# A change to a kernel

A Trainium2 kernel in raw Bass. Each change is traced through the code before it is run; then its result is given, and at the end why.

## The inputs

From the reference program:

~~~python
kernel_name = 'mk_adaln_d1_jaxref_r8_61d2ea'
~~~

The reference program's inputs, by name, type and shape:

~~~text
L0_attn_x: float32 [4, 512, 128]
L0_attn_Wd_q_w: float32 [128, 64]
L0_attn_Wd_q_b: float32 [64]
L0_attn_Wu_q_w: float32 [64, 128]
L0_attn_Wu_q_b: float32 [128]
L0_attn_Wq_r_w: float32 [64, 128]
L0_attn_Wq_r_b: float32 [128]
L0_attn_Wk_r_w: float32 [128, 128]
L0_attn_Wk_r_b: float32 [128]
L0_attn_Wd_kv_w: float32 [128, 64]
L0_attn_Wd_kv_b: float32 [64]
L0_attn_Wu_k_w: float32 [64, 128]
L0_attn_Wu_k_b: float32 [128]
L0_attn_Wu_v_w: float32 [64, 128]
L0_attn_Wu_v_b: float32 [128]
L0_attn_Wo_w: float32 [128, 128]
L0_attn_Wo_b: float32 [128]
L0_ffn_Wg: float32 [128, 8]
L0_ffn_W1: float32 [8, 128, 512]
L0_ffn_b1: float32 [8, 512]
L0_ffn_W2: float32 [8, 512, 128]
L0_ffn_b2: float32 [8, 128]
L0_c: float32 [4, 128]
L0_wmod: float32 [128, 768]
~~~

## The kernel

This version passes the check below. Parts that the changes do not touch are left out, as marked.

~~~python
import numpy as np
import concourse.bass as bass
from concourse import mybir
from contextlib import ExitStack
NB, L, D = 4, 512, 128
NT = NB * L
NH, HD = 16, 8
DC = 64
TC = L // 128
NS = NB * NH // 4
NE, FF, CAP = 8, 512, 2
TOP = NT * CAP // NE
FC = FF // 128
SC = TOP // 128
SCALE = 1.0 / 12.0
EPS = 1e-5
PART_Q = [0, 0, 0, 1, 1, 2]
PART_K = [1, 0, 2, 0, 1, 0]
PR = 8 * len(PART_Q)
HW = D + NE + D
ROUNDS = 15
CHUNKS, SLOT_BANK = ((0, 2), (2, NE)), (2, 6)
M_GA, M_SB, M_CB, M_GB = range(4)
def build(nc, t, out):
    fp32, bf16, fp16, i32 = mybir.dt.float32, mybir.dt.bfloat16, mybir.dt.float16, mybir.dt.int32
    ACT = mybir.ActivationFunctionType
    ALU = mybir.AluOpType
    AX = mybir.AxisListType
    ds = bass.ds
    qs_dram = nc.dram_tensor("q_parts", [NB, len(PART_Q), 2, HD, 8, L], bf16, kind="Internal").ap()
    ks_dram = nc.dram_tensor("k_parts", [NB, len(PART_Q), 2, HD, 8, L], bf16, kind="Internal").ap()
    rows_dram = nc.dram_tensor("rows", [NT, HW], fp32, kind="Internal").ap()
    ctx = ExitStack()
    with ctx:
        def sb(name, shape, dt=fp32):
            return ctx.enter_context(nc.sbuf_tensor(name, shape, dt))
        def sem(name):
            return ctx.enter_context(nc.semaphore(name))
        X = sb("X", [128, NB * TC, D])
# ... lines 40 to 63 left out
        MQ, EK = (sb(n, [128, 2, 2, L], bf16) for n in ("MQ", "EK"))
        MK, EQ = (sb(n, [128, 2, 2, 2, L], bf16) for n in ("MK", "EQ"))
# ... lines 66 to 69 left out
        PT = big[:, :].rearrange("p (u j c q) -> p u j c q", u=2, j=4, c=TC)
        VA = sb("VA", [128, 2, TC, 4, 32])
# ... lines 72 to 74 left out
        def carve():
            at = [0]
            def view(*shape, dt=fp32):
                n = int(np.prod(shape)) * (4 if dt in (fp32, i32) else 2) // 4
                v = big[:, at[0]:at[0] + n]
                at[0] += n
                assert at[0] <= 2 * 4 * TC * L
                v = v if dt == fp32 else v.bitcast(dt)
                names = "abcd"[:len(shape)]
                return v.rearrange(f"p ({' '.join(names)}) -> p {' '.join(names)}", **dict(zip(names, shape)))
            return view
        view = carve()
# ... lines 87 to 91 left out
        def flat(buf, letters):
            axes = " ".join(letters)
            return buf[:].rearrange(f"p {axes} -> p ({axes})")
# ... lines 95 to 99 left out
        rw = sb("rw", [128, NB * TC, D + NE])
# ... lines 101 to 103 left out
        ge = sb("ge", [128, NB * TC * NE])
        stat2, mv2 = sb("stat2", [128, NB * TC, 6]), sb("mv2", [128, NB * TC, 2])
        var2, rstd2 = sb("var2", [128, NB * TC]), sb("rstd2", [128, NB * TC])
        view = carve()
        NSEG = 128 // NE
        sv, junk, gt, eq, ep, sel, pp = (view(128) for _ in range(7))
        cnt3, cnt_gt = (view(4, dt=fp16)[:, 0:w] for w in (3, 1))
        reach3, ge3 = view(3), view(3, 128)
        reached, lim, lim1 = (view(1) for _ in range(3))
        cand3, base, found = view(3, dt=i32), view(1, dt=i32), view(1, dt=i32)
        posi, posa, posb = (view(128, dt=i32) for _ in range(3))
        posa_h, posb_h = view(128, dt=fp16), view(128, dt=fp16)
        one_a, one_b = view(128, 16, dt=fp16), view(128, 32, dt=fp16)
        slots = view(NE * 32)
        assert NSEG * 128 == NT
        ex = sb("ex", [128, 2, SC, HW])
        w1s, w2s = sb("w1s", [D, 2, FF]), sb("w2s", [128, 2, FC, D])
        view = carve()
        exT, hid, yb, gg, ys = view(2, TOP), view(2, FC, TOP), view(2, SC, D), view(2, SC, D), view(2, SC, D)
        idx = sb("idx", [128, NE, SC], i32)
        b1c, b2r = sb("b1c", [128, NE, FC]), sb("b2r", [128, NE, D])
        same_e, lower = sb("same_e", [128, 128], fp16), sb("lower", [128, 128])
        scale_t, cand_t = sb("scale_t", [128, ROUNDS]), sb("cand_t", [128, ROUNDS + 1, 3], i32)
        iota32, tok16 = sb("iota32", [128, 32], fp16), sb("tok16", [128, NSEG], fp16)
        ones = sb("ones", [128, 128])
        ps = ctx.enter_context(nc.psum_tensor("ps", [128, 8, 512], fp32))
        l_x = [sem(f"l_x{b}") for b in range(NB)]
        l_id, l_w, l_tab, l_c = sem("l_id"), sem("l_w"), sem("l_tab"), sem("l_c")
        s_silu, s_mod, s_modc, s_modr = sem("s_silu"), sem("s_mod"), sem("s_modc"), sem("s_modr")
        s_stat, s_ln = sem("s_stat"), sem("s_ln")
        s_const = sem("s_const")
        s_rstd, s_xn = sem("s_rstd"), sem("s_xn")
        s_T, s_hT, s_CT, s_ct, s_V, s_vd = (sem(n) for n in ("s_T", "s_hT", "s_CT", "s_ct", "s_V", "s_vd"))
        s_held = sem("s_held")
# ... lines 138 to 153 left out
        s_st2, s_v2, s_r2, s_xn2, s_xm2, s_h2 = (
            sem(n) for n in ("s_st2", "s_v2", "s_r2", "s_xn2", "s_xm2", "s_h2"))
        s_h2t, s_h2e, s_lg, s_gl, s_ge, s_g1, s_g = (
            sem(n) for n in ("s_h2t", "s_h2e", "s_lg", "s_gl", "s_ge", "s_g1", "s_g"))
        w_out, w_row = sem("w_out"), sem("w_row")
        w_gb = sem("w_gb")
        l_top = sem("l_top")
        s_cnt, s_tot, s_cand, s_sig, s_sel, s_selp, s_tk = (
            sem(n) for n in ("s_cnt", "s_tot", "s_cand", "s_sig", "s_sel", "s_selp", "s_tk"))
        s_one_ab, s_slot, s_idx, s_ones = sem("s_one_ab"), sem("s_slot"), sem("s_idx"), sem("s_ones")
        l_w1 = [sem(f"l_w1_{u}") for u in range(2)]
        l_w2 = [sem(f"l_w2_{u}") for u in range(2)]
        g_in = [sem(f"g_in{u}") for u in range(2)]
        w_sc = [sem(f"w_sc{u}") for u in range(2)]
        s_gt, s_gx, s_gg, s_up, s_gelu, s_dn, s_yb, s_yo = (
            sem(n) for n in ("s_gt", "s_gx", "s_gg", "s_up", "s_gelu", "s_dn", "s_yb", "s_yo"))
        block = ctx.enter_context(nc.Block())
        @block.sync
        def _(sp):
# ... lines 173 to 182 left out
            sp.dma_start(sin_t[:], t["sin"]).then_inc(l_tab, 16)
            sp.dma_start(bv_row[:], t["brow"][0:1, :].to_broadcast([128, D])).then_inc(l_tab, 16)
            sp.dma_start(bo_row[:], t["brow"][1:2, :].to_broadcast([128, D])).then_inc(l_tab, 16)
            sp.dma_start(wo[:], t["wo"]).then_inc(l_tab, 16)
            sp.dma_start(wg[:], t["wg"]).then_inc(l_tab, 16)
            for dst, src in ((b1c, "b1c"), (same_e, "same_e"), (lower, "lower"), (scale_t, "scale_t"), (cand_t, "cand_t"),
                             (iota32, "iota32"), (tok16, "tok16")):
                sp.dma_start(dst[:], t[src]).then_inc(l_top, 16)
            sp.dma_start(b2r[:], t["b2"].unsqueeze(0).to_broadcast([128, NE, D])).then_inc(l_top, 16)
            def store_parts(b, u):
                for buf, dram, order, done, w in ((kp, ks_dram, PART_K, s_kl, w_k),
                                                  (qp, qs_dram, PART_Q, s_ql, w_q)):
                    sp.wait_ge(done, b + 1)
                    places = dram[b].rearrange("j a d h t -> (a d h) j t")
                    for p in range(3):
                        at = [j for j in range(len(order)) if order[j] == p]
                        step = at[1] - at[0] if len(at) > 1 else 1
                        sp.dma_start(
                            places[:, at[0]:at[-1] + 1:step, :],
                            buf[:, u, p, :].unsqueeze(1).to_broadcast([128, len(at), L])).then_inc(w[u], 16)
            def load_group(s, kbuf, qbuf, slot, done):
                for buf, part in ((kbuf, ks_dram), (qbuf, qs_dram)):
                    for half in range(2):
                        if isinstance(s, int):
                            src = part[s // 4:s // 4 + 1, :, half, :, 2 * (s % 4):2 * (s % 4) + 2, :]
                        else:
                            src = part[ds(s // 4, 1), :, half, :, ds((s % 4) * 2, 2), :]
                        rows = slice(64 * half, 64 * half + PR)
                        sp.dma_start(buf[rows, slot, half] if buf in (MK, EQ) else buf[rows, slot],
                                     src.rearrange("o j d i t -> (o j) d (i t)")).then_inc(done, 16)
            def load_max(s, slot):
                sp.wait_ge(s_parts, s + 1)
                for half in range(2):
                    for p in range(3):
                        r = 64 * half + PR + p
                        sp.dma_start(EQ[r:r + 1, slot, half].rearrange("p i q -> p (i q)"),
                                     mxp[8 * half:8 * half + 8, slot, p, :]).then_inc(l_e[slot], 16)
            def step(s, u, more_max=True, more=True):
                if more_max:
                    sp.wait_ge(s_mx, 8 * (s + 2))
                    load_group(s + 3, MK, MQ, 1 - u, l_m[1 - u])
                if more:
                    if not (isinstance(s, int) and s == 0):
                        sp.wait_ge(s_sc, 16 * s)
                    load_group(s + 1, EK, EQ, 1 - u, l_e[1 - u])
                    load_max(s + 1, 1 - u)
# ... lines 229 to 252 left out
            sp.wait_ge(s_gate, 2)
            for b in range(NB):
                sp.dma_start(
                    rows_dram[b * L:(b + 1) * L, D + NE:HW].rearrange("(c p) d -> p c d", p=128),
                    modrow[:, b:b + 1, M_GB * D:(M_GB + 1) * D].to_broadcast([128, TC, D])).then_inc(w_gb, 16)
            for b in range(NB):
                sp.wait_ge(s_x2, b + 1)
                sp.dma_start(out[b].rearrange("(c p) d -> p c d", p=128),
                             x2[:, b * TC:(b + 1) * TC, :]).then_inc(w_out, 16)
            sp.wait_ge(s_g, NB)
            sp.dma_start(rows_dram[:, 0:D + NE].rearrange("(n p) d -> p n d", p=128), rw[:]).then_inc(w_row, 16)
            def load_expert(e, u):
                if isinstance(e, int):
                    a, b = t["w1"][e], t["w2"][e]
                else:
                    a = t["w1"][ds(e, 1)].rearrange("o h f -> (o h) f")
                    b = t["w2"][ds(e, 1)].rearrange("o f h -> (o f) h")
                    sp.wait_ge(s_up, (e - 1) * FC)
                sp.dma_start(w1s[:, u, :], a).then_inc(l_w1[u], 16)
                if not isinstance(e, int):
                    sp.wait_ge(s_dn, e - 1)
                sp.dma_start(w2s[:, u, :, :], b.rearrange("(c p) h -> p c h", p=128)).then_inc(l_w2[u], 16)
# ... lines 275 to 280 left out
        def _(pool):
            for s_ in (s_kt, s_qt, s_kf, s_u, s_qad, s_qf):
                pool.sem_inc(s_, 1)
            for s_ in (*w_k, *w_q):
                pool.sem_inc(s_, 16)
            nc.gpsimd.memset(mhalf[:], -0.5).then_inc(s_const, 1)
            pool.wait_ge(s_const, 1)
            for b in range(NB):
                t4 = slice(b * TC, (b + 1) * TC)
                pool.wait_ge(s_ln, b + 1)
                nc.gpsimd.tensor_tensor(rstd[:, t4], var[:, t4], mhalf[:, t4], ALU.pow).then_inc(s_rstd, 1)
            nc.gpsimd.memset(EK[:], 1.0).then_inc(s_one, 1)
            for buf in (MQ, MK, EQ):
                nc.gpsimd.memset(buf[:], 0.0).then_inc(s_one, 1)
            nc.gpsimd.memset(VA[:], 0.0).then_inc(s_prep, 1)
            pool.wait_ge(s_prep, 1)
            nc.gpsimd.memset(VA[:, :, :, :, HD:HD + 1], 1.0).then_inc(s_prep, 1)
            nc.gpsimd.memset(ones[:], 1.0).then_inc(s_ones, 1)
            nc.gpsimd.memset(wg_wide[:], 0.0).then_inc(s_prep, 1)
            pool.wait_ge(s_prep, 3)
            pool.wait_ge(l_tab, 96)
            nc.gpsimd.tensor_copy(wg_wide[:, 15:143].rearrange("p (e s) -> p e s", e=NE)[:, :, 0:1],
                                  wg[:].unsqueeze(2)).then_inc(s_prep, 1)
            with pool.Fori(0, NB // 2) as it:
                for u in range(2):
                    b = it * 2 + u
                    pool.wait_ge(s_qt, b + 2)
                    nc.gpsimd.tensor_tensor(qad[:], qcs[:], qss[:], ALU.add).then_inc(s_qad, 1)
                    pool.wait_ge(s_qad, b + 2)
                    pool.wait_ge(s_u, b + 2)
                    nc.gpsimd.tensor_tensor(qf[:], qad[:], qu[:], ALU.add).then_inc(s_qf, 1)
                    pool.wait_ge(s_qf, b + 2)
                    pool.wait_ge(s_qh, b + 1)
                    nc.gpsimd.tensor_tensor(qr[:], qf[:], qp[:, u, 0, :], ALU.subtract).then_inc(s_qr, 1)
                    pool.wait_ge(s_qm, b + 1)
                    nc.gpsimd.tensor_tensor(qp[:, u, 2, :], qr[:], qp[:, u, 1, :], ALU.subtract).then_inc(s_ql, 1)
            pool.wait_ge(s_prep, 2)
            def values(s, u):
                if not (isinstance(s, int) and s < 2):
                    pool.wait_ge(s_pv, s - 1)
                pool.sem_inc(s_held, 1)
                src = (Vall[:, s // 4, s % 4] if isinstance(s, int)
                       else Vall[:, ds(s // 4, 1), ds(s % 4, 1)].rearrange("p a b c d -> p (a b c) d"))
                nc.gpsimd.tensor_copy(VA[:, u, :, :, 0:HD],
                                      src.rearrange("p c (j d) -> p c j d", d=HD)).then_inc(s_va, 1)
            def max_parts(s, u):
# ... lines 327 to 329 left out
                pool.sem_inc(s_held, 1)
                nc.gpsimd.tensor_copy(mxp[:, u, 0, :], mxn[:]).then_inc(s_pp, 1)
                pool.wait_ge(s_pp, 3 * s + 1)
                nc.gpsimd.tensor_tensor(mxr[:], mxn[:], mxp[:, u, 0, :], ALU.subtract).then_inc(s_pp, 1)
                pool.wait_ge(s_pp, 3 * s + 2)
                pool.sem_inc(s_held, 1)
                nc.gpsimd.tensor_copy(mxp[:, u, 1, :], mxr[:]).then_inc(s_pp, 1)
                pool.wait_ge(s_pp, 3 * s + 3)
                nc.gpsimd.tensor_tensor(mxp[:, u, 2, :], mxr[:], mxp[:, u, 1, :],
# ... lines 339 to 346 left out
            nc.gpsimd.tensor_tensor(xv, xv, bo_g[:].unsqueeze(2).to_broadcast([128, NB, TC, D]),
                                    ALU.add).then_inc(s_xb, 1)
            with pool.Fori(1, NS // 2 - 1) as it:
                values(it * 2, 0)
# ... lines 351 to 355 left out
            def rstd_2(b):
                t4 = slice(b * TC, (b + 1) * TC)
                pool.wait_ge(s_v2, b + 1)
                nc.gpsimd.tensor_tensor(rstd2[:, t4], var2[:, t4], mhalf[:, 0:TC], ALU.pow).then_inc(s_r2, 1)
            def shift_2(b):
                pool.wait_ge(s_xm2, b + 1)
                nc.gpsimd.tensor_tensor(rw[:, b * TC:(b + 1) * TC, 0:D], xn2[:, b % 2],
                                        modrow[:, b:b + 1, M_SB * D:(M_SB + 1) * D].to_broadcast([128, TC, D]),
                                        ALU.add).then_inc(s_h2, 1)
            rstd_2(0)
            rstd_2(1)
            shift_2(0)
            rstd_2(2)
            values(15, 1)
            shift_2(1)
            shift_2(2)
            rstd_2(3)
            out_rows = out.rearrange("b l d -> (b l) d")
            def gather(e):
                if e >= 2:
                    pool.wait_ge(s_gg, e - 1)
                for c in range(SC):
                    pool.indirect_dma_start(
                        out=ex[:, e % 2, c, :], out_offset=None, in_=rows_dram,
                        in_offset=bass.IndirectOffsetOnAxis(ap=idx[:, e, c:c + 1], axis=0)).then_inc(g_in[e % 2], 16)
            def scatter(e):
                pool.wait_ge(s_yo, e + 1)
                if e > 0:
                    pool.wait_ge(w_sc[(e - 1) % 2], (e - 1) // 2 * 64 + 64)
                for c in range(SC):
                    pool.indirect_dma_start(
                        out=out_rows, out_offset=bass.IndirectOffsetOnAxis(ap=idx[:, e, c:c + 1], axis=0),
                        in_=ys[:, e % 2, c, :], in_offset=None, compute_op=ALU.add).then_inc(w_sc[e % 2], 16)
            pool.wait_ge(w_gb, 16 * NB)
            pool.wait_ge(w_row, 16)
# ... lines 391 to 401 left out
        def _(act):
            act.wait_ge(l_c, 32)
            nc.scalar.activation(se[:, 0, :], cT[:], ACT.Exp, scale=-1.0).then_inc(s_silu, 1)
            def modrow_out(b):
                act.wait_ge(s_mod, b + 2)
                nc.scalar.activation(modrow[:, b, :], ps[:, 2 + b % 2, :], ACT.Copy).then_inc(s_modr, 1)
# ... lines 408 to 410 left out
            def h_out(b):
                act.wait_ge(s_T, b + 1)
                nc.scalar.activation(hT[:, b, :], ps[:, 6 + b % 2, :], ACT.Identity,
                                     bias=modcol[:, 0, b:b + 1], scale=modcol[:, 1, b:b + 1]).then_inc(s_hT, 1)
            def ct_out(b):
                act.wait_ge(s_CT, b + 1)
                nc.scalar.activation(ct[:, b, :], ps[:, b % 2, :], ACT.Identity, bias=bcol[:, 0:1]).then_inc(s_ct, 1)
# ... lines 418 to 441 left out
            def max_out(s):
                act.wait_ge(s_mt, s + 1)
                if not (isinstance(s, int) and s == 0):
                    act.wait_ge(s_parts, s)
                nc.scalar.activation(mxn[:], ps[0:16, 7, 0:128], ACT.Copy).then_inc(s_mn, 1)
            def out_copy(s):
                act.wait_ge(s_pv, s + 1)
                if not (isinstance(s, int) and s == 0):
                    act.wait_ge(s_ot, s)
                nc.scalar.activation(osb[:], ps[:, 6, :], ACT.Copy).then_inc(s_oe, 1)
            def gates_out(b):
                act.wait_ge(s_gl, b + 1)
                cols = slice(b * TC * NE, (b + 1) * TC * NE)
                nc.scalar.activation(ge[:, cols], ps[:, 1, cols], ACT.Exp, scale=-1.0).then_inc(s_ge, 1)
            def step(s, u, prev=True, more_max=True, last=False):
                for n in range(16):
# ... lines 458 to 490 left out
            def gelu(e, u):
                if not (isinstance(e, int) and e < 2):
                    act.wait_ge(s_dn, e - 1)
                for f in range(FC):
                    act.wait_ge(s_up, e * FC + f + 1)
                    bias = b1c[:, e, f:f + 1] if isinstance(e, int) else b1c[:, ds(e, 1), f]
                    nc.scalar.activation(hid[:, u, f, :], ps[:, 1 + f, :], ACT.Gelu, bias=bias).then_inc(s_gelu, 1)
# ... lines 498 to 503 left out
        def _(dve):
# ... lines 505 to 510 left out
            def moments(b):
                t4 = slice(b * TC, (b + 1) * TC)
                dve.wait_ge(l_x[b], 16)
                for n in range(b * TC, (b + 1) * TC):
                    ins = nc.vector.bn_stats(stat[:, n, :], X[:, n, :])
                ins.then_inc(s_stat, 1)
                dve.wait_ge(s_stat, 2 * b + 1)
                for n in range(b * TC, (b + 1) * TC):
                    ins = nc.vector.bn_aggr(mv[:, n, :], stat[:, n, :])
                ins.then_inc(s_stat, 1)
                dve.wait_ge(s_stat, 2 * b + 2)
                nc.vector.tensor_scalar_add(var[:, t4], mv[:, t4, 1], EPS).then_inc(s_ln, 1)
            def norm(b):
                dve.wait_ge(s_rstd, b + 1)
                for n in range(b * TC, (b + 1) * TC):
                    ins = nc.vector.tensor_scalar(xn[:, n, :], X[:, n, :], mv[:, n, 0:1], rstd[:, n:n + 1],
                                                  ALU.subtract, ALU.mult)
                ins.then_inc(s_xn, 1)
# ... lines 529 to 555 left out
            def values_out(b):
                dve.wait_ge(s_V, b + 1)
                nc.vector.tensor_tensor(
                    Vall[:, b], ps[:, 4 + b % 2, :].rearrange("p (c g d) -> p g c d", c=TC, g=4),
                    bv_row[:].rearrange("p (g d) -> p g d", g=4).unsqueeze(2).to_broadcast([128, 4, TC, 32]),
                    ALU.add).then_inc(s_vd, 1)
# ... lines 562 to 567 left out
            with dve.Fori(0, NB // 2) as it:
                for u in range(2):
# ... lines 570 to 573 left out
                    nc.vector.scalar_tensor_tensor(out=kss[:], in0=ps[:, 3, :], scalar=bcol[:, 6:7], in1=sin_t[:],
                                                   op0=ALU.add, op1=ALU.mult).then_inc(s_kt, 1)
                    dve.wait_ge(s_kt, b + 2)
                    nc.vector.tensor_tensor(kad[:], kcs[:], kss[:], ALU.add).then_inc(s_kad, 1)
                    dve.wait_ge(s_kad, b + 1)
                    dve.wait_ge(s_kc, b + 1)
                    nc.vector.scalar_tensor_tensor(out=kf[:], in0=ps[:, 5, :], scalar=bcol[:, 4:5], in1=kad[:],
                                                   op0=ALU.add, op1=ALU.add).then_inc(s_kf, 1)
                    dve.wait_ge(s_qAB, b + 1)
                    dve.wait_ge(s_qad, b + 1)
                    nc.vector.scalar_tensor_tensor(out=qcs[:], in0=ps[:, 6, :], scalar=bcol[:, 2:3], in1=cos_t[:],
                                                   op0=ALU.add, op1=ALU.mult)
                    nc.vector.scalar_tensor_tensor(out=qss[:], in0=ps[:, 7, :], scalar=bcol[:, 3:4], in1=sin_t[:],
                                                   op0=ALU.add, op1=ALU.mult).then_inc(s_qt, 1)
                    dve.wait_ge(s_kh, b + 1)
                    nc.vector.tensor_tensor(kr[:], kf[:], kp[:, u, 0, :], ALU.subtract).then_inc(s_kr, 1)
                    dve.wait_ge(s_km, b + 1)
                    nc.vector.tensor_tensor(kp[:, u, 2, :], kr[:], kp[:, u, 1, :], ALU.subtract).then_inc(s_kl, 1)
            def normed(s):
                dve.wait_ge(s_ot, s + 1)
                o = ps[:, 7, :].rearrange("p (a d) -> p a d", d=32)
                nc.vector.reciprocal(rs[:].unsqueeze(2), o[:, :, HD:HD + 1]).then_inc(s_rs, 1)
                dve.wait_ge(s_rs, s + 1)
                dst = (An[:, s // 4, :, s % 4, :] if isinstance(s, int) else
                       An[:, ds(s // 4, 1), :, ds(s % 4, 1), :].rearrange("p a q g c -> p (a q g) c"))
                nc.vector.tensor_tensor(
                    dst.rearrange("p q (j d) -> p q j d", d=HD),
                    o.rearrange("p (q j) d -> p q j d", j=4)[:, :, :, 0:HD],
                    rs[:].rearrange("p (q j) -> p q j", j=4).unsqueeze(3).to_broadcast([128, TC, 4, HD]),
                    ALU.mult).then_inc(s_no, 1)
            def maxima(s, u, n):
                if n == 0 and not (isinstance(s, int) and s < 2):
                    dve.wait_ge(s_mt, s - 1)
                dve.wait_ge(s_mx, 8 * s + n + 1)
                nc.vector.tensor_reduce(mx[:, u, :].rearrange("p (h a) -> p h a", h=2)[:, :, n],
                                        ps[:, 2 * (n % 2):2 * (n % 2) + 2, :], AX.X, ALU.max,
                                        negate=True).then_inc(s_mxd, 1)
            def step(s, u, prev=True, more_max=True):
                for n in range(8):
                    if more_max:
                        maxima(s + 2, u, n)
                    if n == 5 and prev:
                        normed(s - 2)
            def residual(b):
                t4 = range(b * TC, (b + 1) * TC)
                rows = slice(b * TC, (b + 1) * TC)
                dve.wait_ge(s_y, b + 1)
                nc.vector.tensor_tensor(x2[:, rows], ps[:, 1, :].rearrange("p (c d) -> p c d", c=TC),
                                        X[:, rows, :], ALU.add).then_inc(s_x2, 1)
                dve.wait_ge(s_x2, b + 1)
                for n in t4:
                    ins = nc.vector.bn_stats(stat2[:, n, :], x2[:, n, :])
                ins.then_inc(s_st2, 1)
                dve.wait_ge(s_st2, b * 2 + 1)
                for n in t4:
                    ins = nc.vector.bn_aggr(mv2[:, n, :], stat2[:, n, :])
                ins.then_inc(s_st2, 1)
                dve.wait_ge(s_st2, b * 2 + 2)
                nc.vector.tensor_scalar_add(var2[:, rows], mv2[:, rows, 1], EPS).then_inc(s_v2, 1)
            def normed_2(b):
                dve.wait_ge(s_r2, b + 1)
                if b >= 2:
                    dve.wait_ge(s_h2, b - 1)
                for c in range(TC):
                    n = b * TC + c
                    ins = nc.vector.tensor_scalar(xn2[:, b % 2, c, :], x2[:, n, :], mv2[:, n, 0:1], rstd2[:, n:n + 1],
                                                  ALU.subtract, ALU.mult)
                ins.then_inc(s_xn2, 1)
                dve.wait_ge(s_xn2, b + 1)
                nc.vector.tensor_tensor(xn2[:, b % 2], xn2[:, b % 2],
                                        modrow[:, b:b + 1, M_CB * D:(M_CB + 1) * D].to_broadcast([128, TC, D]),
                                        ALU.mult).then_inc(s_xm2, 1)
                if b == NB - 1:
                    dve.wait_ge(s_xm2, b + 1)
                    dve.wait_ge(s_h2, b)
                    nc.vector.tensor_tensor(rw[:, b * TC:(b + 1) * TC, 0:D], xn2[:, b % 2],
                                            modrow[:, b:b + 1, M_SB * D:(M_SB + 1) * D].to_broadcast([128, TC, D]),
                                            ALU.add).then_inc(s_h2, 1)
            def a_out(b):
                dve.wait_ge(s_aT, b + 1)
                if b >= 2:
                    dve.wait_ge(s_y, b - 1)
                nc.vector.tensor_copy(aT[:, b % 2, :], ps[:, 0, :]).then_inc(s_aTe, 1)
            def h2_out(b):
                dve.wait_ge(s_h2t, b + 1)
                if b >= 2:
                    dve.wait_ge(s_gl, b - 1)
                nc.vector.tensor_copy(h2T[:, b % 2, :], ps[:, 2, :]).then_inc(s_h2e, 1)
            def gates_in(b):
                cols = slice(b * TC * NE, (b + 1) * TC * NE)
                dve.wait_ge(s_ge, b + 1)
                nc.vector.tensor_scalar_add(ge[:, cols], ge[:, cols], 1.0).then_inc(s_g1, 1)
                dve.wait_ge(s_g1, b + 1)
                nc.vector.reciprocal(rw[:, b * TC:(b + 1) * TC, D:D + NE],
                                     ge[:, cols].rearrange("p (n e) -> p n e", e=NE)).then_inc(s_g, 1)
            for n in range(8):
                maxima(0, 0, n)
            for n in range(8):
                maxima(1, 1, n)
            step(0, 0, prev=False)
            step(1, 1, prev=False)
            with dve.Fori(1, NS // 2 - 1) as it:
                step(it * 2, 0)
                step(it * 2 + 1, 1)
# ... lines 678 to 683 left out
            normed_2(0)
            normed(12)
            residual(2)
            normed_2(1)
            h2_out(0)
            normed_2(2)
            h2_out(1)
            normed(13)
            normed(14)
            gates_in(0)
            h2_out(2)
            gates_in(1)
            normed(15)
            a_out(3)
            residual(3)
            normed_2(3)
            gates_in(2)
            h2_out(3)
            dve.wait_ge(s_sig, 1)
            nc.vector.tensor_scalar_add(junk, sv, 1.0).then_inc(s_sig, 1)
            dve.wait_ge(l_top, 16 * 8)
            dve.wait_ge(s_sig, 2)
            nc.vector.reciprocal(sv, junk)
            nc.vector.memset(base, 0)
            nc.vector.tensor_copy(cand3, cand_t[:, 0, :]).then_inc(s_sig, 1)
            gates_in(3)
            dve.wait_ge(s_sig, 3)
            with dve.Fori(0, ROUNDS // 5) as it:
                for v in range(5):
                    k = it * 5 + v
                    for j in range(3):
                        ins = nc.vector.tensor_scalar(ge3[:, j, :], sv, cand3[:, j:j + 1].bitcast(fp32), None, ALU.is_ge,
                                                      ALU.add, accum_out=cnt3[:, j:j + 1])
                    ins.then_inc(s_cnt, 1)
                    dve.wait_ge(s_tot, k + 1)
                    nc.vector.tensor_scalar(reach3, ps[:, 0, 0:3], float(TOP), None, ALU.is_ge, ALU.add,
                                            accum_out=reached).then_inc(s_cand, 1)
                    dve.wait_ge(s_cand, k * 3 + 1)
                    nc.vector.tensor_scalar(found, reached, scale_t[:, ds(k, 1)], None, ALU.mult).then_inc(s_cand, 1)
                    dve.wait_ge(s_cand, k * 3 + 2)
                    nc.vector.scalar_tensor_tensor(
                        out=cand3, in0=cand_t[:, ds(k + 1, 1), :].rearrange("p o j -> p (o j)"), scalar=base,
                        in1=found.to_broadcast([128, 3]), op0=ALU.bitwise_xor, op1=ALU.bitwise_xor)
                    nc.vector.tensor_tensor(base, base, found, ALU.bitwise_xor).then_inc(s_cand, 1)
                    dve.wait_ge(s_cand, k * 3 + 3)
            step_ = [0]
            def link(ins):
                step_[0] += 1
                ins.then_inc(s_tk, 1)
                dve.wait_ge(s_tk, step_[0])
            link(nc.vector.tensor_scalar(gt, sv, base.bitcast(fp32), None, ALU.is_gt, ALU.add, accum_out=cnt_gt))
            link(nc.vector.tensor_scalar(eq, sv, base.bitcast(fp32), None, ALU.is_equal))
            dve.wait_ge(s_ones, 1)
            nc.vector.tensor_tensor_scan(ep, ones[:], eq, 0.0, ALU.mult, ALU.add).then_inc(s_sel, 1)
            dve.wait_ge(s_selp, 1)
            link(nc.vector.tensor_scalar(lim1, ps[:, 0, 0:1], -1.0, float(TOP), ALU.mult, ALU.add))
            link(nc.vector.tensor_tensor(lim, lim1, ps[:, 0, 1:2], ALU.subtract))
            link(nc.vector.scalar_tensor_tensor(out=junk, in0=ep, scalar=lim, in1=eq, op0=ALU.is_le, op1=ALU.mult))
            link(nc.vector.tensor_tensor(sel, junk, gt, ALU.add))
            nc.vector.tensor_tensor_scan(pp, ones[:], sel, 0.0, ALU.mult, ALU.add).then_inc(s_sel, 1)
            dve.wait_ge(s_selp, 2)
            nc.vector.scalar_tensor_tensor(out=junk, in0=pp, scalar=ps[:, 0, 2:3], in1=sel, op0=ALU.add,
                                           op1=ALU.mult).then_inc(s_sel, 1)
            dve.wait_ge(s_selp, 3)
            link(nc.vector.tensor_scalar(posi, ps[:, 1, 0:128], -1.0, None, ALU.add))
# ... lines 749 to 752 left out
            def rows_up(e, u):
                dve.wait_ge(s_gt, e + 1)
                nc.vector.tensor_copy(exT[:, u, :], ps[:, 0, :]).then_inc(s_gx, 1)
            def factors(e, u):
                if not (isinstance(e, int) and e < 2):
                    dve.wait_ge(s_yo, e - 1)
                g = ex[:, u, :, D + e:D + e + 1] if isinstance(e, int) else ex[:, u, :, ds(e + D, 1)]
                nc.vector.tensor_tensor(gg[:, u], ex[:, u, :, D + NE:HW], g.to_broadcast([128, SC, D]),
                                        ALU.mult).then_inc(s_gg, 1)
            for n, (first, last) in enumerate(CHUNKS):
                t16 = slice(first * NSEG, last * NSEG)
# ... lines 764 to 783 left out
            def gated(e, u):
                dve.wait_ge(s_dn, e + 1)
                b2v = b2r[:, e:e + 1, :] if isinstance(e, int) else b2r[:, ds(e, 1), :]
                nc.vector.tensor_tensor(yb[:, u], ps[:, 5 + u, :].rearrange("p (c d) -> p c d", c=SC),
                                        b2v.to_broadcast([128, SC, D]), ALU.add).then_inc(s_yb, 1)
                dve.wait_ge(s_yb, e + 1)
                dve.wait_ge(s_gg, e + 1)
                if not (isinstance(e, int) and e < 2):
                    dve.wait_ge(w_sc[u], (e // 2) * 64)
                nc.vector.tensor_tensor(ys[:, u], yb[:, u], gg[:, u], ALU.mult).then_inc(s_yo, 1)
            rows_up(1, 1)
            factors(1, 1)
# ... lines 796 to 804 left out
        def _(pe):
# ... lines 806 to 810 left out
            def modrows(b):
                if b >= 2:
                    pe.wait_ge(s_modr, b - 1)
                mm(ps[:, 2 + b % 2, :], se[:, 3, b:b + 1].to_broadcast([D, 128]), wmod[:, 2 * D:6 * D],
                   start=True, stop=True).then_inc(s_mod, 1)
# ... lines 816 to 863 left out
            def max_unit(s, u, n):
                i, qc = n // 4, n % 4
                if n == 0:
                    pe.wait_ge(l_m[u], (s // 2 + 1) * 64)
                if not (isinstance(s, int) and 8 * s + n < 2):
                    pe.wait_ge(s_mxd, 8 * s + n - 1)
                for half in range(2):
                    ins = mm(ps[:, 2 * (n % 2) + half, :], MQ[:, u, i, qc * 128:(qc + 1) * 128], MK[:, u, half, i, :],
                             start=True, stop=True)
                ins.then_inc(s_mx, 1)
            def max_turn(s, u):
                pe.wait_ge(s_mxd, 8 * s + 8)
                if not (isinstance(s, int) and s < 4):
                    pe.wait_ge(s_no, s - 3)
                if not (isinstance(s, int) and s == 0):
                    pe.wait_ge(s_mn, s)
                nc.tensor.transpose(ps[0:16, 7, 0:128], mx[:, u, :], ident[:]).then_inc(s_mt, 1)
            def exp_unit(s, u, n):
                i, kc, half = n // 8, (n // 2) % 4, n % 2
                if n == 0:
                    pe.wait_ge(l_e[u], (s // 2 + 1) * 160)
                if not (isinstance(s, int) and 16 * s + n < 2):
                    pe.wait_ge(s_ex, 16 * s + n - 1)
                mm(ps[:, 4 + half, :], EK[:, u, i, kc * 128:(kc + 1) * 128], EQ[:, u, half, i, :],
                   start=True, stop=True).then_inc(s_sc, 1)
# ... lines 889 to 902 left out
            def out_turn(s):
                pe.wait_ge(s_oe, s + 1)
                pe.wait_ge(s_mn, s + 4 if not isinstance(s, int) else min(s + 4, NS))
                if not (isinstance(s, int) and s == 0):
                    pe.wait_ge(s_no, s)
                for c in range(TC):
                    ins = nc.tensor.transpose(ps[:, 7, c * 128:(c + 1) * 128], osb[:, c * 128:(c + 1) * 128], ident[:])
                ins.then_inc(s_ot, 1)
            def turn_a(b):
                pe.wait_ge(s_no, 4 * b + 4)
                if b >= 1:
                    pe.wait_ge(s_aTe, b)
                for c in range(TC):
                    ins = nc.tensor.transpose(ps[:, 0, c * 128:(c + 1) * 128],
                                              An[:, b, c].rearrange("p g d -> p (g d)"), ident[:])
                ins.then_inc(s_aT, 1)
            def project(b):
                pe.wait_ge(s_aTe, b + 1)
                if b >= 1:
                    pe.wait_ge(s_x2, b)
                if b == NB - 1:
                    pe.wait_ge(s_ge, b)
                for c in range(TC):
                    ins = mm(ps[:, 1, c * 128:(c + 1) * 128], aT[:, b % 2, c * 128:(c + 1) * 128],
                             wo_g[:, b, :], start=True, stop=True)
                ins.then_inc(s_y, 1)
            def turn_h(b):
                pe.wait_ge(s_h2, b + 1)
                if b >= 1:
                    pe.wait_ge(s_h2e, b)
                for c in range(TC):
                    ins = nc.tensor.transpose(ps[:, 2, c * 128:(c + 1) * 128], rw[:, b * TC + c, 0:D], ident[:])
                ins.then_inc(s_h2t, 1)
            def route(b):
# ... lines 937 to 944 left out
                if b >= 1:
                    pe.wait_ge(s_ge, b)
                for c in range(TC):
                    n = b * TC + c
# ... lines 949 to 951 left out
            def beside_14(n):
                for at, stage, b in ((0, turn_a, 0), (1, project, 0), (2, turn_a, 1), (4, project, 1),
                                     (5, turn_a, 2), (7, project, 2)):
                    if n == at:
                        stage(b)
            def step(s, u, prev=True, prev2=True, more_max=True, turn=True, beside=None):
                for n in range(8):
                    if n == 1 and turn:
# ... lines 960 to 1011 left out
            with pe.Fori(0, ROUNDS // 5) as it:
                for v in range(5):
                    pe.wait_ge(s_cnt, it * 5 + v + 1)
                    mm(ps[:, 0, 0:3], same_e[:], cnt3, start=True, stop=True).then_inc(s_tot, 1)
            pe.wait_ge(s_sel, 1)
            mm(ps[:, 0, 0:1], same_e[:], cnt_gt, start=True, stop=True)
            mm(ps[:, 0, 1:2], lower[:], ep[:, 127:128], start=True, stop=True).then_inc(s_selp, 1)
            pe.wait_ge(s_sel, 2)
            mm(ps[:, 0, 2:3], lower[:], pp[:, 127:128], start=True, stop=True).then_inc(s_selp, 1)
            pe.wait_ge(s_sel, 3)
            nc.tensor.transpose(ps[:, 1, 0:128], junk, ident[:]).then_inc(s_selp, 1)
            def turn(e, u):
                pe.wait_ge(g_in[u], (e // 2 + 1) * 64)
                if not (isinstance(e, int) and e == 0):
                    pe.wait_ge(s_gx, e)
                for c in range(SC):
                    ins = nc.tensor.transpose(ps[:, 0, c * 128:(c + 1) * 128], ex[:, u, c, 0:D], ident[:])
                ins.then_inc(s_gt, 1)
            for n, (first, last) in enumerate(CHUNKS):
                pe.wait_ge(s_one_ab, n + 1)
# ... lines 1032 to 1042 left out
            def up(e, u, chunks):
                if 0 in chunks:
                    pe.wait_ge(s_gx, e + 1)
                    pe.wait_ge(l_w1[u], (e // 2 + 1) * 16)
                for f in chunks:
                    if not (isinstance(e, int) and e == 0):
                        pe.wait_ge(s_gelu, (e - 1) * FC + f + 1)
                    mm(ps[:, 1 + f, :], w1s[:, u, f * 128:(f + 1) * 128], exT[:, u, :],
                       start=True, stop=True).then_inc(s_up, 1)
            def down(e, u):
                pe.wait_ge(s_gelu, e * FC + FC)
                pe.wait_ge(l_w2[u], (e // 2 + 1) * 16)
                if not (isinstance(e, int) and e < 2):
                    pe.wait_ge(s_yb, e - 1)
                for c in range(SC):
                    for f in range(FC):
                        ins = mm(ps[:, 5 + u, c * 128:(c + 1) * 128], hid[:, u, f, c * 128:(c + 1) * 128],
                                 w2s[:, u, f, :], start=f == 0, stop=f == FC - 1)
                ins.then_inc(s_dn, 1)
            def expert(e, u):
                up(e, u, range(1, FC - 1))
                turn(e + 1, 1 - u)
                up(e, u, range(FC - 1, FC))
                up(e + 1, 1 - u, range(1))
                down(e, u)
# ... lines 1068 to 1076 left out
def tables():
    ids = np.arange(D // 2, dtype=np.float32)
    theta = (np.float32(10000.0) ** (np.float32(-2.0) * ids) / np.float32(D // 2)).astype(np.float32)
    r = np.arange(L, dtype=np.float32)[None, :] * theta[:, None]
    cos, sin = np.repeat(np.cos(r), 2, 0), np.repeat(np.sin(r), 2, 0)
    sin[0::2] *= -1.0
    return cos.astype(np.float32), sin.astype(np.float32)
def kernel(**inputs):
# ... lines 1085 to 1095 left out
    arrays = {
# ... lines 1097 to 1106 left out
        "cos": cos[order], "sin": sin[order],
        "wo": a["Wo_w"][vorder, :],
        "wg": a["Wg"],
        "ident": np.eye(128, dtype=np.float32),
        "w1": a["W1"], "w2": a["W2"], "b2": a["b2"],
        "b1c": a["b1"].reshape(NE, FC, 128).transpose(2, 0, 1),
        "same_e": (seg[:, None] == seg[None, :]).astype(np.float16),
        "lower": ((seg[:, None] == seg[None, :]) & (part[:, None] < part[None, :])).astype(np.float32),
        "scale_t": np.tile(2.0 ** (2 * np.arange(ROUNDS - 1, -1, -1)), (128, 1)).astype(np.float32),
        "cand_t": np.tile(np.append(np.arange(1, 4) * 4 ** np.arange(ROUNDS - 1, -1, -1)[:, None], [[0, 0, 0]], 0),
                          (128, 1, 1)).astype(np.int32),
        "iota32": np.tile(np.arange(32), (128, 1)).astype(np.float16),
        "tok16": (np.arange(128 // NE)[None, :] * 128 + part[:, None]).astype(np.float16),
    }
    arrays = {k: np.ascontiguousarray(v) for k, v in arrays.items()}
    nc = bacc.Bacc("TRN2", target_bir_lowering=False, num_devices=1)
    t = {k: nc.dram_tensor("in_" + k, list(v.shape), mybir.dt.from_np(v.dtype), kind="ExternalInput").ap()
         for k, v in arrays.items()}
    out = nc.dram_tensor("out", [NB, L, D], mybir.dt.float32, kind="ExternalOutput").ap()
# ... lines 1126 to 1129 left out
~~~

## The check

Each version is built for the chip and then run in the instruction-level simulator with its race detector on. The run must end, and the outputs must be finite and agree with the reference within bounds. A version can fail by a data race, a semaphore race, a deadlock, NaN or inf, wrong values, a read of memory that it has not written, or a refusal by the build. The simulator fills memory that was never written with NaN and refuses most reads of bytes that still belong to an earlier tile.

## Change 1, to the kernel above

~~~diff
--- before.py
+++ after.py
@@ -19,6 +19,7 @@
 PR = 8 * len(PART_Q)
 HW = D + NE + D
 ROUNDS = 15
+EXACT = 10
 CHUNKS, SLOT_BANK = ((0, 2), (2, NE)), (2, 6)
 M_GA, M_SB, M_CB, M_GB = range(4)
 def build(nc, t, out):
@@ -110,7 +111,7 @@
         cnt3, cnt_gt = (view(4, dt=fp16)[:, 0:w] for w in (3, 1))
         reach3, ge3 = view(3), view(3, 128)
         reached, lim, lim1 = (view(1) for _ in range(3))
-        cand3, base, found = view(3, dt=i32), view(1, dt=i32), view(1, dt=i32)
+        cand, next4, found = view(2, 4, dt=i32), view(4), view(1, dt=i32)
         posi, posa, posb = (view(128, dt=i32) for _ in range(3))
         posa_h, posb_h = view(128, dt=fp16), view(128, dt=fp16)
         one_a, one_b = view(128, 16, dt=fp16), view(128, 32, dt=fp16)
@@ -123,9 +124,9 @@
         idx = sb("idx", [128, NE, SC], i32)
         b1c, b2r = sb("b1c", [128, NE, FC]), sb("b2r", [128, NE, D])
         same_e, lower = sb("same_e", [128, 128], fp16), sb("lower", [128, 128])
-        scale_t, cand_t = sb("scale_t", [128, ROUNDS]), sb("cand_t", [128, ROUNDS + 1, 3], i32)
+        scale_t, cand_t = sb("scale_t", [128, ROUNDS]), sb("cand_t", [128, ROUNDS + 1, 4], i32)
         iota32, tok16 = sb("iota32", [128, 32], fp16), sb("tok16", [128, NSEG], fp16)
-        ones = sb("ones", [128, 128])
+        ones, minus1 = sb("ones", [128, 128]), sb("minus1", [128, 128])
         ps = ctx.enter_context(nc.psum_tensor("ps", [128, 8, 512], fp32))
         l_x = [sem(f"l_x{b}") for b in range(NB)]
         l_id, l_w, l_tab, l_c = sem("l_id"), sem("l_w"), sem("l_tab"), sem("l_c")
@@ -160,6 +161,7 @@
         l_top = sem("l_top")
         s_cnt, s_tot, s_cand, s_sig, s_sel, s_selp, s_tk = (
             sem(n) for n in ("s_cnt", "s_tot", "s_cand", "s_sig", "s_sel", "s_selp", "s_tk"))
+        s_next, s_reach, s_found = sem("s_next"), sem("s_reach"), sem("s_found")
         s_one_ab, s_slot, s_idx, s_ones = sem("s_one_ab"), sem("s_slot"), sem("s_idx"), sem("s_ones")
         l_w1 = [sem(f"l_w1_{u}") for u in range(2)]
         l_w2 = [sem(f"l_w2_{u}") for u in range(2)]
@@ -259,7 +261,7 @@
                 sp.wait_ge(s_x2, b + 1)
                 sp.dma_start(out[b].rearrange("(c p) d -> p c d", p=128),
                              x2[:, b * TC:(b + 1) * TC, :]).then_inc(w_out, 16)
-            sp.wait_ge(s_g, NB)
+            sp.wait_ge(s_g, 1)
             sp.dma_start(rows_dram[:, 0:D + NE].rearrange("(n p) d -> p n d", p=128), rw[:]).then_inc(w_row, 16)
             def load_expert(e, u):
                 if isinstance(e, int):
@@ -296,6 +298,7 @@
             pool.wait_ge(s_prep, 1)
             nc.gpsimd.memset(VA[:, :, :, :, HD:HD + 1], 1.0).then_inc(s_prep, 1)
             nc.gpsimd.memset(ones[:], 1.0).then_inc(s_ones, 1)
+            nc.gpsimd.memset(minus1[:], -1.0).then_inc(s_g1, 1)
             nc.gpsimd.memset(wg_wide[:], 0.0).then_inc(s_prep, 1)
             pool.wait_ge(s_prep, 3)
             pool.wait_ge(l_tab, 96)
@@ -370,6 +373,11 @@
             shift_2(1)
             shift_2(2)
             rstd_2(3)
+            pool.wait_ge(s_ge, NB)
+            nc.gpsimd.tensor_tensor(ge[:], ge[:], ones[:], ALU.add).then_inc(s_g1, 1)
+            pool.wait_ge(s_g1, 2)
+            nc.gpsimd.tensor_tensor(rw[:, :, D:D + NE], ge[:].rearrange("p (n e) -> p n e", e=NE),
+                                    minus1[:].rearrange("p (n e) -> p n e", e=NE), ALU.pow).then_inc(s_g, 1)
             out_rows = out.rearrange("b l d -> (b l) d")
             def gather(e):
                 if e >= 2:
@@ -659,13 +667,6 @@
                 if b >= 2:
                     dve.wait_ge(s_gl, b - 1)
                 nc.vector.tensor_copy(h2T[:, b % 2, :], ps[:, 2, :]).then_inc(s_h2e, 1)
-            def gates_in(b):
-                cols = slice(b * TC * NE, (b + 1) * TC * NE)
-                dve.wait_ge(s_ge, b + 1)
-                nc.vector.tensor_scalar_add(ge[:, cols], ge[:, cols], 1.0).then_inc(s_g1, 1)
-                dve.wait_ge(s_g1, b + 1)
-                nc.vector.reciprocal(rw[:, b * TC:(b + 1) * TC, D:D + NE],
-                                     ge[:, cols].rearrange("p (n e) -> p n e", e=NE)).then_inc(s_g, 1)
             for n in range(8):
                 maxima(0, 0, n)
             for n in range(8):
@@ -690,42 +691,53 @@
             h2_out(1)
             normed(13)
             normed(14)
-            gates_in(0)
             h2_out(2)
-            gates_in(1)
             normed(15)
             a_out(3)
             residual(3)
             normed_2(3)
-            gates_in(2)
             h2_out(3)
             dve.wait_ge(s_sig, 1)
             nc.vector.tensor_scalar_add(junk, sv, 1.0).then_inc(s_sig, 1)
             dve.wait_ge(l_top, 16 * 8)
             dve.wait_ge(s_sig, 2)
             nc.vector.reciprocal(sv, junk)
-            nc.vector.memset(base, 0)
-            nc.vector.tensor_copy(cand3, cand_t[:, 0, :]).then_inc(s_sig, 1)
-            gates_in(3)
+            nc.vector.tensor_copy(cand[:, 0], cand_t[:, 0, :]).then_inc(s_sig, 1)
             dve.wait_ge(s_sig, 3)
-            with dve.Fori(0, ROUNDS // 5) as it:
+            def counts(now):
+                for j in range(3):
+                    ins = nc.vector.tensor_scalar(ge3[:, j, :], sv, now[:, j:j + 1].bitcast(fp32), None, ALU.is_ge,
+                                                  ALU.add, accum_out=cnt3[:, j:j + 1])
+                ins.then_inc(s_cnt, 1)
+            def reach(k):
+                dve.wait_ge(s_tot, k + 1)
+                nc.vector.tensor_scalar(reach3, ps[:, 0, 0:3], float(TOP), None, ALU.is_ge, ALU.add,
+                                        accum_out=reached).then_inc(s_reach, 1)
+                dve.wait_ge(s_reach, k + 1)
+            assert 2 * (EXACT + 1) <= 24
+            with dve.Fori(0, EXACT // 5) as it:
                 for v in range(5):
                     k = it * 5 + v
-                    for j in range(3):
-                        ins = nc.vector.tensor_scalar(ge3[:, j, :], sv, cand3[:, j:j + 1].bitcast(fp32), None, ALU.is_ge,
-                                                      ALU.add, accum_out=cnt3[:, j:j + 1])
-                    ins.then_inc(s_cnt, 1)
-                    dve.wait_ge(s_tot, k + 1)
-                    nc.vector.tensor_scalar(reach3, ps[:, 0, 0:3], float(TOP), None, ALU.is_ge, ALU.add,
-                                            accum_out=reached).then_inc(s_cand, 1)
-                    dve.wait_ge(s_cand, k * 3 + 1)
-                    nc.vector.tensor_scalar(found, reached, scale_t[:, ds(k, 1)], None, ALU.mult).then_inc(s_cand, 1)
-                    dve.wait_ge(s_cand, k * 3 + 2)
+                    counts(cand[:, 0])
+                    nc.vector.tensor_tensor(next4, cand_t[:, ds(k + 1, 1), :].rearrange("p o j -> p (o j)"),
+                                            cand[:, 0, 3:4].to_broadcast([128, 4]), ALU.add).then_inc(s_next, 1)
+                    reach(k)
+                    dve.wait_ge(s_next, k + 1)
                     nc.vector.scalar_tensor_tensor(
-                        out=cand3, in0=cand_t[:, ds(k + 1, 1), :].rearrange("p o j -> p (o j)"), scalar=base,
-                        in1=found.to_broadcast([128, 3]), op0=ALU.bitwise_xor, op1=ALU.bitwise_xor)
-                    nc.vector.tensor_tensor(base, base, found, ALU.bitwise_xor).then_inc(s_cand, 1)
-                    dve.wait_ge(s_cand, k * 3 + 3)
+                        out=cand[:, 0], in0=reached.to_broadcast([128, 4]), scalar=scale_t[:, ds(k, 1)], in1=next4,
+                        op0=ALU.mult, op1=ALU.add).then_inc(s_cand, 1)
+                    dve.wait_ge(s_cand, k + 1)
+            for k in range(EXACT, ROUNDS):
+                now, then = cand[:, (k - EXACT) % 2], cand[:, (k - EXACT + 1) % 2]
+                counts(now)
+                reach(k)
+                nc.vector.tensor_scalar(found, reached, scale_t[:, k:k + 1], None, ALU.mult).then_inc(s_found, 1)
+                dve.wait_ge(s_found, k - EXACT + 1)
+                nc.vector.scalar_tensor_tensor(
+                    out=then, in0=cand_t[:, k + 1, :], scalar=now[:, 3:4], in1=found.to_broadcast([128, 4]),
+                    op0=ALU.bitwise_xor, op1=ALU.bitwise_xor).then_inc(s_cand, 1)
+                dve.wait_ge(s_cand, k + 1)
+            base = then[:, 3:4]
             step_ = [0]
             def link(ins):
                 step_[0] += 1
@@ -1019,6 +1031,7 @@
             pe.wait_ge(s_sel, 2)
             mm(ps[:, 0, 2:3], lower[:], pp[:, 127:128], start=True, stop=True).then_inc(s_selp, 1)
             pe.wait_ge(s_sel, 3)
+            pe.wait_ge(s_ge, NB)
             nc.tensor.transpose(ps[:, 1, 0:128], junk, ident[:]).then_inc(s_selp, 1)
             def turn(e, u):
                 pe.wait_ge(g_in[u], (e // 2 + 1) * 64)
@@ -1113,7 +1126,7 @@
         "same_e": (seg[:, None] == seg[None, :]).astype(np.float16),
         "lower": ((seg[:, None] == seg[None, :]) & (part[:, None] < part[None, :])).astype(np.float32),
         "scale_t": np.tile(2.0 ** (2 * np.arange(ROUNDS - 1, -1, -1)), (128, 1)).astype(np.float32),
-        "cand_t": np.tile(np.append(np.arange(1, 4) * 4 ** np.arange(ROUNDS - 1, -1, -1)[:, None], [[0, 0, 0]], 0),
+        "cand_t": np.tile(np.append(np.array([1, 2, 3, 0]) * 4 ** np.arange(ROUNDS - 1, -1, -1)[:, None], [[0] * 4], 0),
                           (128, 1, 1)).astype(np.int32),
         "iota32": np.tile(np.arange(32), (128, 1)).astype(np.float16),
         "tok16": (np.arange(128 // NE)[None, :] * 128 + part[:, None]).astype(np.float16),
~~~

### Trace

1. The diff in order.
 - `EXACT = 10` is a new constant.
 - `cand3, base, found` become `cand` [128,2,4] i32, `next4` [128,4] fp32 and `found`, all in `big`.
 - `cand_t` widens to four columns; `minus1` [128,128] is new.
 - Semaphores `s_next`, `s_reach`, `s_found` are new.
 - SP waits `s_g >= 1` instead of NB before the `rw` store.
 - Pool gains a memset of `minus1` (`s_g1`), then `wait s_ge NB`, an add into `ge`, and a pow into `rw[:, :, D:D + NE]` (`s_g`).
 - DVE loses `gates_in` and its four calls.
 - The search loop splits into 10 arithmetic rounds in a Fori and 5 unrolled xor rounds.
 - PE gains `wait_ge(s_ge, NB)` before the transpose into bank 1.
 - The host's `cand_t` gains a fourth column of zeros.

2. Scratch layout. In words: seven views end at 896, the two count views at 900, `reach3` at 903, `ge3` at 1287, three scalars at 1290. `cand` takes 1290..1297, `next4` 1298..1301, `found` 1302. The old set ended at 1295, so later views move by 8 words. `one_a` starts at 1815, `one_b` at 2839, `slots` at 4887 and ends at 5143, far below 16384. Does the shift create a new overlap with the expert views? `exT` is 0..1023, `hid` 1024..5119, `yb` from 5120. `slots` formerly ended at 5135, so its last expert already crossed into `yb[0]`. The start of expert 7's slots moves from 5103 to 5111; the same pairs of views meet as before, so the existing orderings between them are the ones needed.

3. SBUF outside `big`: `minus1` adds 512 bytes and `cand_t` 64. The total cannot be formed from the printed lines, and the growth is small. Three more semaphores against the 256 on the core, of which some are reserved, leaves room on the printed declarations.

4. The SP wait. Does one `s_g` cover every byte of `rw`? Columns 128..135 are written by Pool's single pow, which raises `s_g`. Columns 0..127 for b = 0..2 come from `shift_2`, earlier on Pool. For b = 3 they come from DVE with `s_h2` reaching 4. Pool passes `s_ge >= 4` only after ACT's `gates_out(3)`, which waits `s_gl >= 4`. The start of PE's `route` is left out, but DVE's `h2_out(3)` waits `s_h2t >= 4` and `turn_h(3)` waits `s_h2 >= 4`. The logits of batch 3 need that `h2T`, so the chain reaches the DVE write. The store is ordered.

5. Pool's operands. Who writes `ones` before the Pool add? The memset of `ones` sits before the memset of `wg_wide`, and `pool.wait_ge(s_prep, 3)` needs the latter's completion (VA 1, VA ones 2, wg_wide 3). The Trainium skill warns that Q7 cores are not ordered against each other, but core k handles partitions 16k..16k+15 in each of these operations, so each core reads what it wrote itself. `minus1` raises `s_g1` to 1 and the add raises it to 2, both on Pool; `wait_ge(s_g1, 2)` needs both. Shapes: `ge` is 4*4*8 = 128 columns, viewed as [16,8], matching `rw[:, :, 128:136]` and `minus1`. All operands are SBUF, legal for GpSimd. The value (1 + exp(-x))^-1 equals the former reciprocal.

6. Can the Pool wait deadlock? It comes after `rstd_2(3)` and `shift_2(2)`, the last Pool work that the routing chain for batch 3 needs. DVE proceeds to `normed_2(3)` and `h2_out(3)` without the gates, PE routes, and ACT raises `s_ge` to 4. Formerly DVE waited for the same value before the first count, so ACT cannot need any search result to reach it.

7. Waits removed with `gates_in`: DVE's `s_ge >= 1..4` and its own `s_g1`. What did these protect? ACT reads bank 1 in `gates_out`. `project(3)` writes bank 1 only after its own `s_ge >= 3`, and `residual(3)` reads after `s_y`, so ACT is finished with batches 0..2. `residual(2)` precedes `h2_out(0)` on DVE, so a route fed by `h2T` follows it. The next use after the gates is the transpose into `ps[:, 1, 0:128]`: formerly `s_sel >= 3` implied DVE had seen `s_ge = 4`. Now it does not, yet PE itself waits `s_ge >= NB` right before. DVE's read of bank 1 for `posi` follows `s_selp >= 3`. Covered. The search matmuls use bank 0, which `gates_out` does not read.

8. Arithmetic rounds by hand. Start: `cand[:,0]` = [1,2,3,0]*4^14, with `s_sig` 3 waited. k = 0: three counts with `s_cnt` 1; `next4` = [1,2,3,0]*4^13 + 0; `reach(0)` waits `s_tot >= 1`, then `s_reach >= 1`; `s_next >= 1`; the result is reached*4^14 + `next4`; column 3 holds the new base. k = 5 is the same shape, with scale 4^9 and `next4` multiples of 4^8. k = 9: `next4` has multiples of 4^4 = 2^8, and all values stay below 2^30, so at most 22 significant bits; the fp32 datapath is exact below 24 bits. int32 inputs are converted, and the output converts back exactly. Digits of base, found and next do not overlap, so addition equals xor.

9. Hazards in a round. `next4` is overwritten only after `s_cand >= k` of the round before. `cand` is overwritten by the final op after `s_reach` and `s_next`, both later on the DVE queue than the count reads. `reached` is read after its wait. PE's write to bank 0 for round k+1 needs `s_cnt >= k+2`, issued after DVE's read raised `s_reach`. `cnt3` is rewritten after `s_tot >= k+1`. Nothing is left open.

10. Xor rounds. k = 10: now = slot 0, then = slot 1, `cand_t` row 11, `s_found >= 1`, `s_cand >= 11`. k = 12: slots 0 and 1, `s_found >= 3`, `s_cand >= 13`. k = 14: now = slot 0, then = slot 1, row 15 is zeros, `s_found >= 5`, `s_cand >= 15`. All three xor operands are int32 and the Trainium skill says 4-byte pointer scalars pass as raw bits in bit-vector mode. `base = then[:, 3:4]` is slot 1 column 3, the finished 30-bit value. Counts total 10 + 5 = 15 against PE's 3*5 turns.

11. Builder and host side: `np.append` joins (15,4) with (1,4), giving 16 rows; the maximum 3*4^14 fits int32. The new scalar operand `scale_t[:, ds(k, 1)]` is a [128,1] fp32 pointer, the same form formerly taken by `tensor_scalar`. `s_cand` now has one increment per round, consistent in both loops. `l_top` still counts eight loads.

12. Weighing: every new wait matches its increments, and the arithmetic stays exact. The riskiest new access is the bank 1 transpose after DVE stopped waiting for the gates; it is closed by `pe.wait_ge(s_ge, NB)`. The store of `rw` behind a single `s_g` is closed by Pool's `s_ge` wait. The remaining doubt lies in the left-out parts of `route`, `weigh` and `gates_prep`. The forecast is a pass.

Verdict before the run: it passes the check (chance of passing: 88 in 100).

### Result

The version passed the check.

## Why change 1 passed

A near version failed with a data race:

~~~text
PsumBankConflict: PSUM bank conflict (core 0): PE WRITE(ps) and the earlier Activation READ(ps) both use PSUM bank 1, partitions 0-31, and nothing orders them: the earlier instruction is Activation instruction #326 and engine PE is only synchronized with Activation instructions through #325.
Prior Instruction I-1260 : ACT Activation wait:S[s_gl]>=4 out=[dt.float32@ge_set+96:[[128, 128], [1, 32]]] in=[dt.float32@ps_set+608:[[4096, 128], [1, 32]], 0, -1, 0] func=ActivationFunctionType.Exp  update:S[s_ge]++1
[cut]
~~~

From that version to this one:

~~~diff
--- before.py
+++ after.py
@@ -1032,4 +1032,5 @@
             mm(ps[:, 0, 2:3], lower[:], pp[:, 127:128], start=True, stop=True).then_inc(s_selp, 1)
             pe.wait_ge(s_sel, 3)
+            pe.wait_ge(s_ge, NB)
             nc.tensor.transpose(ps[:, 1, 0:128], junk, ident[:]).then_inc(s_selp, 1)
             def turn(e, u):
~~~

The easiest break was PSUM bank 1. `gates_out(3)` on ACT reads columns 96 to 127 of `ps[:, 1, cols]`, and PE later transposes `junk` into `ps[:, 1, 0:128]`.

In the old kernel `gates_in(3)` made DVE wait for `s_ge` to reach 4 before the search. PE's `pe.wait_ge(s_sel, 3)` therefore carried that order along. The change moves the gates to Pool and removes the DVE waits, so `s_sel` no longer says anything about ACT's last read.

The added `pe.wait_ge(s_ge, NB)` restores the order directly: the fourth increment of `s_ge` comes from that activation itself.

The near version differs only by that line. Its message names a PE write against the ACT Exp that waits `S[s_gl]>=4`, reads `ps_set+608` (512 for bank 1, plus 96) and updates `s_ge`. PE was synchronized only through Activation #325, and the read is #326. The cut message does not print the PE instruction; it is likely the transpose of `junk`.

The rule comes from the message and the Trainium skill's PSUM page: two engines on one bank and quadrant must be ordered, whatever the columns. The skill says an overlap raises `PSUM_COLLISION`. Whether the two would overlap in time on a chip, after fifteen search rounds, was not run.

The trace in hindsight. The forecast was right. Step 7 decided it: it listed the waits that left with `gates_in`, saw that `s_sel` at 3 no longer implied `s_ge` at 4, and found the line that closes the gap. The near run confirms exactly that.



Step 4's chain for the `rw` store passes through lines of `route` that are left out, and step 3 could not total SBUF. The pass settles that the memory fits, and in the simulator that the single `s_g` wait orders the store and that the ten arithmetic rounds followed by five xor rounds give results within the bounds.

To carry over. When work that waited on a semaphore moves to another engine, list the later PSUM writes that relied on the old engine's wait through a second semaphore, and check by bank that each is still ordered after the last reader.
